# Deeper gather and split lookahead, a rescheduled final group, and smaller DMA scratch in the DLRM interaction and MLP kernel

A Trainium2 kernel in raw Bass, reviewed for correctness before it was run.

## The reference

~~~python
import numpy as np
import jax
import jax.numpy as jnp
def _softmax(x, axis=-1):
    return jax.nn.softmax(x, axis=axis)
def _gelu(x):
    return jax.nn.gelu(x, approximate=True)
def _silu(x):
    return jax.nn.silu(x)
def _sigmoid(x):
    return jax.nn.sigmoid(x)
def _layernorm(x, axis=-1, eps=1e-05):
    m = jnp.mean(x, axis=axis, keepdims=True)
    v = jnp.var(x, axis=axis, keepdims=True)
    return (x - m) / jnp.sqrt(v + eps)
def _scatter_add(tgt, idx, src, axis=0):
    return tgt.at[idx].add(src)
def _segment_sum(src, seg, n):
    return jax.ops.segment_sum(src, seg, n)
kernel_name = 'mk_dlrm_tower_d1_rec_r8_b8615d'
def setup_inputs(seed: int=0):
    np.random.seed(seed)
    _w = jnp.asarray
    def _rec_inputs():
        import jax
        import jax.numpy as jnp
        _tk = jax.random.key(seed)
        ids = jnp.stack([jax.random.randint(jax.random.fold_in(_tk, 200 + f), (2048,), 0, v, jnp.int32) for f, v in enumerate([1250, 12500, 1250, 12500, 125000, 1250, 1000, 1250, 12500, 1250, 12500, 12500, 1250, 12500, 1000, 12500, 12500, 1000, 1250, 1250, 1000, 1000, 1250, 1250, 1250, 1250])], axis=1)
        tbl_0 = 0.05 * jax.random.normal(jax.random.fold_in(_tk, 500 + 0), (1250, 128), jnp.float32)
        tbl_1 = 0.05 * jax.random.normal(jax.random.fold_in(_tk, 500 + 1), (12500, 128), jnp.float32)
        tbl_2 = 0.05 * jax.random.normal(jax.random.fold_in(_tk, 500 + 2), (1250, 128), jnp.float32)
        tbl_3 = 0.05 * jax.random.normal(jax.random.fold_in(_tk, 500 + 3), (12500, 128), jnp.float32)
        tbl_4 = 0.05 * jax.random.normal(jax.random.fold_in(_tk, 500 + 4), (125000, 128), jnp.float32)
        tbl_5 = 0.05 * jax.random.normal(jax.random.fold_in(_tk, 500 + 5), (1250, 128), jnp.float32)
        tbl_6 = 0.05 * jax.random.normal(jax.random.fold_in(_tk, 500 + 6), (1000, 128), jnp.float32)
        tbl_7 = 0.05 * jax.random.normal(jax.random.fold_in(_tk, 500 + 7), (1250, 128), jnp.float32)
        tbl_8 = 0.05 * jax.random.normal(jax.random.fold_in(_tk, 500 + 8), (12500, 128), jnp.float32)
        tbl_9 = 0.05 * jax.random.normal(jax.random.fold_in(_tk, 500 + 9), (1250, 128), jnp.float32)
        tbl_10 = 0.05 * jax.random.normal(jax.random.fold_in(_tk, 500 + 10), (12500, 128), jnp.float32)
        tbl_11 = 0.05 * jax.random.normal(jax.random.fold_in(_tk, 500 + 11), (12500, 128), jnp.float32)
        tbl_12 = 0.05 * jax.random.normal(jax.random.fold_in(_tk, 500 + 12), (1250, 128), jnp.float32)
        tbl_13 = 0.05 * jax.random.normal(jax.random.fold_in(_tk, 500 + 13), (12500, 128), jnp.float32)
        tbl_14 = 0.05 * jax.random.normal(jax.random.fold_in(_tk, 500 + 14), (1000, 128), jnp.float32)
        tbl_15 = 0.05 * jax.random.normal(jax.random.fold_in(_tk, 500 + 15), (12500, 128), jnp.float32)
        tbl_16 = 0.05 * jax.random.normal(jax.random.fold_in(_tk, 500 + 16), (12500, 128), jnp.float32)
        tbl_17 = 0.05 * jax.random.normal(jax.random.fold_in(_tk, 500 + 17), (1000, 128), jnp.float32)
        tbl_18 = 0.05 * jax.random.normal(jax.random.fold_in(_tk, 500 + 18), (1250, 128), jnp.float32)
        tbl_19 = 0.05 * jax.random.normal(jax.random.fold_in(_tk, 500 + 19), (1250, 128), jnp.float32)
        tbl_20 = 0.05 * jax.random.normal(jax.random.fold_in(_tk, 500 + 20), (1000, 128), jnp.float32)
        tbl_21 = 0.05 * jax.random.normal(jax.random.fold_in(_tk, 500 + 21), (1000, 128), jnp.float32)
        tbl_22 = 0.05 * jax.random.normal(jax.random.fold_in(_tk, 500 + 22), (1250, 128), jnp.float32)
        tbl_23 = 0.05 * jax.random.normal(jax.random.fold_in(_tk, 500 + 23), (1250, 128), jnp.float32)
        tbl_24 = 0.05 * jax.random.normal(jax.random.fold_in(_tk, 500 + 24), (1250, 128), jnp.float32)
        tbl_25 = 0.05 * jax.random.normal(jax.random.fold_in(_tk, 500 + 25), (1250, 128), jnp.float32)
        _rk = jax.random.fold_in(_tk, 7)
        r_bottom_output = -0.000520686 + 1.00062 * jax.random.normal(jax.random.fold_in(_rk, 101), (2048, 128), jnp.float32)
        W_top1 = 0.0456912 * jax.random.normal(jax.random.fold_in(_tk, 801), (479, 512), jnp.float32)
        W_top2 = 0.0441942 * jax.random.normal(jax.random.fold_in(_tk, 802), (512, 256), jnp.float32)
        W_top3 = 0.0625 * jax.random.normal(jax.random.fold_in(_tk, 803), (256, 1), jnp.float32)
        b_top1 = jnp.zeros((512,), jnp.float32)
        b_top2 = jnp.zeros((256,), jnp.float32)
        return (r_bottom_output, ids, tbl_0, tbl_1, tbl_2, tbl_3, tbl_4, tbl_5, tbl_6, tbl_7, tbl_8, tbl_9, tbl_10, tbl_11, tbl_12, tbl_13, tbl_14, tbl_15, tbl_16, tbl_17, tbl_18, tbl_19, tbl_20, tbl_21, tbl_22, tbl_23, tbl_24, tbl_25, W_top1, b_top1, W_top2, b_top2, W_top3)
    r_bottom_output, ids, tbl_0, tbl_1, tbl_2, tbl_3, tbl_4, tbl_5, tbl_6, tbl_7, tbl_8, tbl_9, tbl_10, tbl_11, tbl_12, tbl_13, tbl_14, tbl_15, tbl_16, tbl_17, tbl_18, tbl_19, tbl_20, tbl_21, tbl_22, tbl_23, tbl_24, tbl_25, W_top1, b_top1, W_top2, b_top2, W_top3 = _rec_inputs()
    def _L0_rec_setup():
        import jax, jax.numpy as jnp
        import numpy as np
        NUM_FEATURES = 27
        _TRIU_I, _TRIU_J = np.triu_indices(NUM_FEATURES, k=1)
        key = jax.random.key(seed)
        k1, k2 = jax.random.split(key)
        bottom_output = jax.random.normal(k1, (2048, 128), dtype=jnp.float32)
        embeddings = jax.random.normal(k2, (2048, 26, 128), dtype=jnp.float32)
        return {'bottom_output': bottom_output, 'embeddings': embeddings}
    _L0_rec_all = _L0_rec_setup()
    _L0_rec_in = {k: v for k, v in _L0_rec_all.items() if k in ()}
    del _L0_rec_all
    return {'r_bottom_output': r_bottom_output, 'ids': ids, 'tbl_0': tbl_0, 'tbl_1': tbl_1, 'tbl_2': tbl_2, 'tbl_3': tbl_3, 'tbl_4': tbl_4, 'tbl_5': tbl_5, 'tbl_6': tbl_6, 'tbl_7': tbl_7, 'tbl_8': tbl_8, 'tbl_9': tbl_9, 'tbl_10': tbl_10, 'tbl_11': tbl_11, 'tbl_12': tbl_12, 'tbl_13': tbl_13, 'tbl_14': tbl_14, 'tbl_15': tbl_15, 'tbl_16': tbl_16, 'tbl_17': tbl_17, 'tbl_18': tbl_18, 'tbl_19': tbl_19, 'tbl_20': tbl_20, 'tbl_21': tbl_21, 'tbl_22': tbl_22, 'tbl_23': tbl_23, 'tbl_24': tbl_24, 'tbl_25': tbl_25, 'W_top1': W_top1, 'b_top1': b_top1, 'W_top2': W_top2, 'b_top2': b_top2, 'W_top3': W_top3}
def reference(r_bottom_output, ids, tbl_0, tbl_1, tbl_2, tbl_3, tbl_4, tbl_5, tbl_6, tbl_7, tbl_8, tbl_9, tbl_10, tbl_11, tbl_12, tbl_13, tbl_14, tbl_15, tbl_16, tbl_17, tbl_18, tbl_19, tbl_20, tbl_21, tbl_22, tbl_23, tbl_24, tbl_25, W_top1, b_top1, W_top2, b_top2, W_top3):
    import jax
    import jax.numpy as jnp
    def _L0_rec_ref(bottom_output, embeddings):
        import jax, jax.numpy as jnp
        import numpy as np
        NUM_FEATURES = 27
        _TRIU_I, _TRIU_J = np.triu_indices(NUM_FEATURES, k=1)
        all_emb = jnp.concatenate([bottom_output[:, None, :], embeddings], axis=1)
        gram = jnp.einsum('bfd,bgd->bfg', all_emb, all_emb)
        return gram[:, _TRIU_I, _TRIU_J]
    e = jnp.stack([tbl_0[ids[:, 0]], tbl_1[ids[:, 1]], tbl_2[ids[:, 2]], tbl_3[ids[:, 3]], tbl_4[ids[:, 4]], tbl_5[ids[:, 5]], tbl_6[ids[:, 6]], tbl_7[ids[:, 7]], tbl_8[ids[:, 8]], tbl_9[ids[:, 9]], tbl_10[ids[:, 10]], tbl_11[ids[:, 11]], tbl_12[ids[:, 12]], tbl_13[ids[:, 13]], tbl_14[ids[:, 14]], tbl_15[ids[:, 15]], tbl_16[ids[:, 16]], tbl_17[ids[:, 17]], tbl_18[ids[:, 18]], tbl_19[ids[:, 19]], tbl_20[ids[:, 20]], tbl_21[ids[:, 21]], tbl_22[ids[:, 22]], tbl_23[ids[:, 23]], tbl_24[ids[:, 24]], tbl_25[ids[:, 25]]], axis=1)
    z = _L0_rec_ref(r_bottom_output, e)
    z = z.reshape(z.shape[0], -1)
    h = jnp.concatenate([z, r_bottom_output], axis=1)
    h = jnp.maximum(h @ W_top1 + b_top1, 0.0)
    h = jnp.maximum(h @ W_top2 + b_top2, 0.0)
    y = h @ W_top3
    return y
_drawn_inputs = setup_inputs
def setup_inputs(seed=0):
    import zlib
    import numpy as np
    out = dict(_drawn_inputs(seed))
    spreads = {'b_top1': (0.0, 0.1), 'b_top2': (0.0, 0.1)}
    factors = {}
    for name, (base, spread) in spreads.items():
        noise = np.random.default_rng([zlib.crc32(name.encode()), seed]).standard_normal(out[name].shape)
        drawn = base * np.exp(spread * noise) if base else spread * noise
        out[name] = jnp.asarray(drawn.astype(out[name].dtype))
    for name, factor in factors.items():
        out[name] = (out[name] * factor).astype(out[name].dtype)
    return out
~~~

## The kernel before

This version passed the check below.

~~~python
import concourse.bass as bass
import numpy as np
from concourse import mybir
from contextlib import ExitStack
P = 128
BATCH = 2048
TILES = BATCH // P
D = 128
TABLES = 26
SLOTS = TABLES + 1
PAD = 32
NG = SLOTS - 1
HALF = SLOTS // 2
PAIRS = SLOTS * (SLOTS - 1) // 2
N1, N2 = 512, 256
C1 = N1 // P
PARTS = 2
ALWAYS = 16
SOMETIMES = 4
HOT = TABLES - ALWAYS
HOT_BASE = HOT - SOMETIMES
FOUR = 4
BLOCKS = P // PAD
TILE_COLUMNS = BLOCKS * (1 + ALWAYS // FOUR)
BOTTOM_SLOT = ALWAYS + SOMETIMES
ROWS = 128
RING = 3
TURNED = 2
EARLY = 4
XTILES = 4
WIDE = 2 * P
STAGES = 5
ONEHOTS = 5
BOTTOMS = 6
PIECE_MAX = 4
RUNS = 2
GROUPS_PER_BANK = 16
CHUNKS = [min(P, PAIRS - P * c) for c in range(-(-PAIRS // P))]
GROUPS = TILES // 2
HOTS = [HOT_BASE] + [HOT] * (GROUPS - 1)
FIRST = [sum(HOTS[:n]) for n in range(GROUPS + 1)]
LOOKUPS = [(n, u) for n in range(GROUPS) for u in range(HOTS[n])]
UNITS = []
for _t in range(TILES):
    if HOTS[_t // 2] == HOT_BASE:
        UNITS.append((_t, None))
    UNITS += [(_t, _j) for _j in range(BLOCKS)]
UNITS_OF = {b: [n for n, (t, j) in enumerate(UNITS) if BLOCKS * t + (j or 0) == b] for b in range(TILES * BLOCKS)}
JOBS = [(2 * m, 2 * m + 1) for m in range(GROUPS - 1)] + [(TILES - 2,), (TILES - 1,)]
JOB_OF = {t: (g, tiles.index(t)) for g, tiles in enumerate(JOBS) for t in tiles}
def hot_slot(u):
    return BOTTOM_SLOT + 1 + u if u < HOT_BASE else ALWAYS + u - HOT_BASE
def pieces(chunks):
    count = -(-chunks // PIECE_MAX)
    return [-(-chunks * h // count) for h in range(count + 1)]
def pick(rows):
    order = sorted(range(TABLES), key=lambda f: (rows[f], f))
    return order[:HOT], sorted(order[HOT:])
def features(hot, gathered):
    return [1 + f for f in gathered + hot[HOT_BASE:]] + [0] + [1 + f for f in hot[:HOT_BASE]]
def pair_row(a, b):
    f, g = min(a, b), max(a, b)
    return f * SLOTS - f * (f + 1) // 2 + g - f - 1
def folded_pairs():
    out = []
    for e in range(HALF, HALF + PAIRS):
        r, c = e // NG, e % NG
        if c >= HALF - r:
            out.append((HALF - r, c + 1))
        else:
            out.append((HALF + r, HALF + 1 + r + c))
    return out
def build(nc, table, rows_in, hot_ids, hot_tables, bottom_t, w1, b1, w2, row_vecs, out):
    fp32, fp32r, i16, i32 = mybir.dt.float32, mybir.dt.float32r, mybir.dt.int16, mybir.dt.int32
    ALU = mybir.AluOpType
    ACT = mybir.ActivationFunctionType
    HC = [t.shape[1] // D for t in hot_tables]
    HC_MAX = max(HC)
    PIECE = [pieces(c) for c in HC]
    FIRST_PIECE = [sum(len(p) - 1 for p in PIECE[:u]) for u in range(HOT + 1)]
    PIECE_OF = [(u, h) for u in range(HOT) for h in range(len(PIECE[u]) - 1)]
    ASKED = [(i, u, h) for i, (n, u) in enumerate(LOOKUPS) for h in range(len(PIECE[u]) - 1)]
    ASKED_AT = {(i, h): p for p, (i, u, h) in enumerate(ASKED)}
    PRODUCTS = [[PARTS * sum(HC[:u]) for u in range(h + 1)] for h in HOTS]
    SLICES = RUNS * BLOCKS * 2
    with ExitStack() as ctx:
        def sb(name, shape, dt=fp32):
            return ctx.enter_context(nc.sbuf_tensor(name, shape, dt))
        def ps(name, shape, dt=fp32):
            return ctx.enter_context(nc.psum_tensor(name, shape, dt))
        def sem(name):
            return ctx.enter_context(nc.semaphore(name))
        ident = sb("ident", [P, P])
        rows_sb = sb("rows_sb", [P, (TILES + 1) * TILE_COLUMNS], i32)
        idx = rows_sb[:, 0:TILES * TILE_COLUMNS]
        X = sb("X", [P, RING, BLOCKS, D])
        planes = sb("planes", [P, TURNED, BLOCKS, 2, D], i16)
        turned = sb("turned", [P, TURNED, 2 * BLOCKS, P], i16)
        XT = sb("XT", [P, XTILES, P, SLOTS])
        ids_wide = sb("ids_wide", [ROWS, HOT, WIDE], i16)
        row_number = sb("row_number", [P, HC_MAX], i16)
        row_value = sb("row_value", [P, HC_MAX])
        stage_sb = sb("stage_sb", [ROWS, STAGES * PIECE_MAX * D])
        stage = [stage_sb[:, PIECE_MAX * D * s:PIECE_MAX * D * (s + 1)] for s in range(STAGES)]
        tab = [sb(f"tab{u}", [ROWS, PARTS, HC[u] * D], fp32r) for u in range(HOT)]
        onehot = [sb(f"onehot{s}", [ROWS, PIECE_MAX, WIDE], fp32r) for s in range(ONEHOTS)]
        bottomT = sb("bottomT", [P, BOTTOMS, P])
        Z = sb("Z", [P, NG, PAD])
        folded = sb("folded", [P, HALF + 1, NG])
        fill_mask = sb("fill_mask", [P, HALF - 1, HALF - 1])
        w1_sb = sb("w1_sb", [P, len(CHUNKS) + 1, N1])
        w2_sb = sb("w2_sb", [P, C1, N2])
        b1_sb = sb("b1_sb", [P, C1])
        vec_sb = sb("vec_sb", [P, 2, N2])
        h1T = stage_sb[:, 0:C1 * 2 * P].rearrange("p (c s) -> p c s", c=C1)
        zt_at = [C1 * 2 * P + len(CHUNKS) * 2 * P * s for s in range(3)]
        ZT = [stage_sb[:, zt_at[s]:zt_at[s + 1]].rearrange("p (c t s) -> p c t s", t=2, s=P) for s in range(2)]
        h2 = sb("h2", [P, N2])
        y = sb("y", [P, TILES])
        xt_ps = ps("xt_ps", [P, 512])
        gram_ps = ps("gram_ps", [P, 2, 512])
        hot_ps = [ps(f"hot_ps{b}", [P, 512]) for b in range(2)]
        zt_ps = ps("zt_ps", [P, 512])
        h2_ps = ps("h2_ps", [P, 512])
        h1_ps = ps("h1_ps", [P, 512])
        rows_loaded = sem("rows_loaded")
        idx_ready = sem("idx_ready")
        gathered = [sem(f"gathered{g}") for g in range(RING)]
        ids_low_in = sem("ids_low_in")
        ids_high_in = sem("ids_high_in")
        stage_in = [sem(f"stage_in{s}") for s in range(STAGES)]
        bottom_in = [sem(f"bottom_in{s}") for s in range(BOTTOMS // 2)]
        w1_in = sem("w1_in")
        w2_in = sem("w2_in")
        b1_in = sem("b1_in")
        vecs_in = sem("vecs_in")
        ident_zero = sem("ident_zero")
        ident_ready = sem("ident_ready")
        mask_ones = sem("mask_ones")
        mask_ready = sem("mask_ready")
        rows_counted = sem("rows_counted")
        row_values = sem("row_values")
        pads_zero = sem("pads_zero")
        part0 = sem("part0")
        part1 = sem("part1")
        onehot_ready = sem("onehot_ready")
        piece_used = sem("piece_used")
        hot_full = sem("hot_full")
        hot_placed = sem("hot_placed")
        bottom_placed = sem("bottom_placed")
        planes_ready = sem("planes_ready")
        turned_in = [sem(f"turned_in{s}") for s in range(TURNED)]
        xt_moved = sem("xt_moved")
        gram_full = sem("gram_full")
        z_ready = sem("z_ready")
        folded_high = sem("folded_high")
        folded_all = sem("folded_all")
        zt_full = sem("zt_full")
        zt_moved = sem("zt_moved")
        h1_full = sem("h1_full")
        h1_moved = sem("h1_moved")
        h2_full = sem("h2_full")
        h2_moved = sem("h2_moved")
        prod_done = sem("prod_done")
        y_out = sem("y_out")
        block = ctx.enter_context(nc.Block())
        def wait(eng, s, value):
            if value > 0:
                eng.wait_ge(s, value)
        def h1_bank(g, c):
            if g < len(JOBS) - 1:
                return h1_ps[:, 2 * P * (c % 2):2 * P * (c % 2) + P * len(JOBS[g])]
            return (h1_ps, xt_ps, hot_ps[0], hot_ps[1])[c][:, 0:P]
        def slice_of(b, begin=0, end=RUNS):
            n = b // (2 * BLOCKS) + 1
            if n == GROUPS:
                return n, 0, 0
            at = RUNS * (b % (2 * BLOCKS))
            return n, PRODUCTS[n][-1] * (at + begin) // SLICES, PRODUCTS[n][-1] * (at + end) // SLICES
        def ended(b):
            n, low, high = slice_of(b)
            return [FIRST[n] + u for u in range(HOTS[n % GROUPS]) if low < PRODUCTS[n % GROUPS][u + 1] <= high]
        def pieces_ended(b):
            n, low, high = slice_of(b)
            return [ASKED_AT[FIRST[n] + u, h] for u in range(HOTS[n % GROUPS]) for h in range(len(PIECE[u]) - 1)
                    if low < PRODUCTS[n % GROUPS][u] + PARTS * PIECE[u][h + 1] <= high]
        def is_last(p):
            i, u, h = ASKED[p]
            return h == len(PIECE[u]) - 2
        def wait_bottom(eng, t):
            eng.wait_ge(bottom_in[t // 2 % 3], 16 * (t // BOTTOMS + 1))
        @block.sync
        def _(sp):
            LOW = HOT // 2
            def turn(n):
                sp.wait_ge(planes_ready, n + 1)
                wait(sp, xt_moved, n - TURNED + 1)
                sp.dma_start_transpose(turned[:, n % TURNED, :, :], planes[:, n % TURNED, :, :, :].rearrange("p k h d -> p (k h d)")
                                       ).then_inc(turned_in[n % TURNED], 16)
            def load_low_ids(n):
                if n > 0:
                    sp.wait_ge(onehot_ready, ASKED_AT[FIRST[n - 1] + LOW, 0])
                sp.dma_start(ids_wide[:, 0:LOW, :], hot_ids[n:n + 1, 0:LOW, :].to_broadcast([ROWS, LOW, WIDE])
                             ).then_inc(ids_low_in, 16)
            def load_high_ids(n):
                wait(sp, onehot_ready, ASKED_AT[FIRST[n], 0])
                sp.dma_start(ids_wide[:, LOW:HOTS[n], :],
                             hot_ids[n:n + 1, LOW:HOTS[n], :].to_broadcast([ROWS, HOTS[n] - LOW, WIDE])
                             ).then_inc(ids_high_in, 16)
            def load_piece(q):
                u, h = PIECE_OF[q]
                begin, end = PIECE[u][h], PIECE[u][h + 1]
                wait(sp, part1, q - STAGES + 1)
                sp.dma_start(stage[q % STAGES][:, 0:D * (end - begin)], hot_tables[u][:, D * begin:D * end]
                             ).then_inc(stage_in[q % STAGES], 16)
            def load_bottom(k):
                slot = k % (BOTTOMS // 2)
                if k >= BOTTOMS // 2:
                    sp.wait_ge(h1_full, C1 * (k - BOTTOMS // 2 + 1))
                    sp.wait_ge(bottom_placed, 2 * (k - BOTTOMS // 2 + 1))
                sp.dma_start(bottomT[:, 2 * slot:2 * slot + 2, :], bottom_t[:, 2 * k:2 * k + 2, :]
                             ).then_inc(bottom_in[slot], 16)
            sp.dma_start(rows_sb[:], rows_in).then_inc(rows_loaded, 16)
            load_piece(0)
            load_low_ids(0)
            for q in range(1, STAGES):
                load_piece(q)
            load_high_ids(0)
            for q in range(STAGES, FIRST_PIECE[HOT_BASE]):
                load_piece(q)
            sp.dma_start(b1_sb[:], b1).then_inc(b1_in, 16)
            load_bottom(0)
            load_low_ids(1)
            turn(0)
            turn(1)
            load_high_ids(1)
            for q in range(FIRST_PIECE[HOT_BASE], FIRST_PIECE[HOT_BASE + 1]):
                load_piece(q)
            for b in range(1, EARLY):
                for n in UNITS_OF[b]:
                    turn(n)
                for q in range(FIRST_PIECE[HOT_BASE + b], FIRST_PIECE[HOT_BASE + b + 1]):
                    load_piece(q)
            load_bottom(1)
            load_bottom(2)
            sp.dma_start(w1_sb[:], w1).then_inc(w1_in, 16)
            sp.dma_start(w2_sb[:], w2).then_inc(w2_in, 16)
            sp.dma_start(vec_sb[:], row_vecs.to_broadcast([P, 2, N2])).then_inc(vecs_in, 16)
            for b in range(EARLY, TILES * BLOCKS):
                for n in UNITS_OF[b]:
                    turn(n)
                n = b // (2 * BLOCKS)
                if b % (2 * BLOCKS) == 0 and 2 <= n + 1 < GROUPS:
                    load_low_ids(n + 1)
                if b % (2 * BLOCKS) == 2 and 2 <= n + 1 < GROUPS:
                    load_high_ids(n + 1)
                if b % (2 * BLOCKS) == 3 and BOTTOMS // 2 <= n + 1 < GROUPS:
                    load_bottom(n + 1)
            sp.wait_ge(prod_done, TILES)
            sp.dma_start(out, y[:]).then_inc(y_out, 16)
            sp.wait_ge(y_out, 16)
        @block.gpsimd
        def _(pool):
            pool.memset(ident[:], 0.0).then_inc(ident_zero, 1)
            pool.wait_ge(ident_zero, 1)
            pool.affine_select(out=ident[:], in_=ident[:], compare_op=ALU.not_equal, fill=1.0, base=0,
                               pattern=[[-1, P]], channel_multiplier=1).then_inc(ident_ready, 1)
            pool.iota(row_number[:], pattern=[[ROWS, HC_MAX]], base=0, channel_multiplier=1
                      ).then_inc(rows_counted, 1)
            pool.memset(fill_mask[:], 1.0).then_inc(mask_ones, 1)
            pool.wait_ge(mask_ones, 1)
            pool.affine_select(out=fill_mask[:], in_=fill_mask[:], compare_op=ALU.is_ge, fill=0.0,
                               base=HALF - 2, pattern=[[-1, HALF - 1], [-1, HALF - 1]], channel_multiplier=0
                               ).then_inc(mask_ready, 1)
            pool.wait_ge(idx_ready, 1)
            for n, (t, j) in enumerate(UNITS):
                wait(pool, planes_ready, n - RING + 1)
                for k in range(FOUR):
                    column = TILE_COLUMNS * t + (k if j is None else BLOCKS + FOUR * j + k)
                    pool.indirect_dma_start(X[:, n % RING, k, :], None, table,
                                            bass.IndirectOffsetOnAxis(idx[:, column:column + 1], 0)
                                            ).then_inc(gathered[n % RING], 16)
        @block.tensor
        def _(pe):
            def gram(b, run):
                t, j = b // BLOCKS, b % BLOCKS
                if run == 0:
                    pe.wait_ge(xt_moved, UNITS_OF[b][-1] + 1)
                    if j == 0:
                        pe.wait_ge(hot_placed, FIRST[t // 2 + 1])
                        pe.wait_ge(bottom_placed, t + 1)
                        wait(pe, z_ready, t)
                count = PAD // RUNS
                for pos in range(PAD * j + count * run, PAD * j + count * (run + 1)):
                    group, q = pos // 4, pos % 4
                    at = NG * (group % GROUPS_PER_BANK)
                    sample = XT[:, t % XTILES, pos, :]
                    mm = pe.matmul(gram_ps[PAD * q:PAD * q + SLOTS, group // GROUPS_PER_BANK, at:at + NG],
                                   sample, sample[:, 1:SLOTS], start=True, stop=True)
                if run == RUNS - 1:
                    mm.then_inc(gram_full, 1)
            def lookups(n, begin, end):
                for at in range(begin, end):
                    u = sum(1 for p in PRODUCTS[n][1:] if p <= at)
                    i = FIRST[n] + u
                    c, part = (at - PRODUCTS[n][u]) // PARTS, (at - PRODUCTS[n][u]) % PARTS
                    if at == PRODUCTS[n][u]:
                        wait(pe, hot_placed, i - 1)
                    h = sum(1 for begin in PIECE[u][1:] if begin <= c)
                    p = ASKED_AT[i, h]
                    if part == 0 and c == PIECE[u][h]:
                        if n < 2:
                            pe.wait_ge(part0, FIRST_PIECE[u] + h + 1)
                            pe.wait_ge(part1, FIRST_PIECE[u] + h + 1)
                        pe.wait_ge(onehot_ready, p + 1)
                    mm = pe.matmul(hot_ps[i % 2][:, 0:WIDE], tab[u][:, part, D * c:D * (c + 1)],
                                   onehot[p % ONEHOTS][:, c - PIECE[u][h], :],
                                   start=(c == 0 and part == 0), stop=(c == HC[u] - 1 and part == PARTS - 1))
                    if at + 1 == PRODUCTS[n][u + 1]:
                        mm.then_inc(hot_full, 1)
                    elif part == PARTS - 1 and c + 1 == PIECE[u][h + 1]:
                        mm.then_inc(piece_used, 1)
            def lookup_run(b, run):
                n, low, high = slice_of(b, run, run + 1)
                lookups(n, low, high)
            def z_transposes(t):
                pe.wait_ge(folded_all, t + 1)
                wait(pe, zt_moved, t)
                pairs = folded[:].rearrange("p r c -> p (r c)")[:, HALF:HALF + PAIRS]
                for c, k in enumerate(CHUNKS):
                    mm = pe.transpose(zt_ps[0:k, P * c:P * (c + 1)], pairs[:, P * c:P * c + k], ident[:])
                mm.then_inc(zt_full, 1)
            def layer1(g, c):
                tiles = JOBS[g]
                count = len(tiles)
                if c == 0:
                    if g == 0:
                        pe.wait_ge(w1_in, 16)
                    pe.wait_ge(zt_moved, tiles[-1] + 1)
                    wait_bottom(pe, tiles[0])
                if g == len(JOBS) - 1:
                    pe.wait_ge(h1_moved, C1 * g)
                    pe.wait_ge(xt_moved, len(UNITS))
                    pe.wait_ge(hot_placed, len(LOOKUPS))
                elif c % 2 == 0:
                    wait(pe, h1_moved, C1 * g + c)
                bottom = tiles[0] % BOTTOMS
                pe.matmul(h1_bank(g, c), w1_sb[:, len(CHUNKS), P * c:P * (c + 1)],
                          bottomT[:, bottom:bottom + count, :], start=True, stop=False)
                for j, k in enumerate(CHUNKS):
                    mm = pe.matmul(h1_bank(g, c), w1_sb[0:k, j, P * c:P * (c + 1)],
                                   ZT[g % 2][0:k, j, 0:count, :], start=False, stop=(j == len(CHUNKS) - 1))
                mm.then_inc(h1_full, 1)
            def layer2(t):
                g = JOB_OF[t][0]
                if t == 0:
                    pe.wait_ge(w2_in, 16)
                wait(pe, h2_moved, t)
                for c in range(C1):
                    pe.wait_ge(h1_moved, C1 * g + c + 1)
                    mm = pe.matmul(h2_ps[:, 0:N2], h1T[:, c, P * (t % 2):P * (t % 2 + 1)], w2_sb[:, c, :],
                                   start=(c == 0), stop=(c == C1 - 1))
                mm.then_inc(h2_full, 1)
            def mlp(t, j):
                g = t // 2 - 1
                if j == 1 and t > 0:
                    z_transposes(t - 1)
                if t == TILES - 1 and j >= 2:
                    layer1(len(JOBS) - 2, 2 * (j - 2))
                    layer1(len(JOBS) - 2, 2 * (j - 2) + 1)
                if g >= 0:
                    if t % 2 == 0 and j >= 2:
                        layer1(g, j - 2)
                    if t % 2 == 1 and j < 2:
                        layer1(g, j + 2)
                    if t % 2 == 1 and j >= 2:
                        layer2(2 * g + j - 2)
            def step(b):
                lookup_run(b, 0)
                gram(b, 0)
                for run in range(1, RUNS):
                    lookup_run(b, run)
                    gram(b, run)
                mlp(b // BLOCKS, b % BLOCKS)
            pe.wait_ge(ident_ready, 1)
            pe.wait_ge(pads_zero, 2)
            for u in range(HOT_BASE):
                lookups(0, PRODUCTS[0][u], PRODUCTS[0][u + 1])
            for b in range(TILES * BLOCKS):
                step(b)
            z_transposes(TILES - 1)
            layer2(TILES - 2)
            for c in range(C1):
                layer1(len(JOBS) - 1, c)
            layer2(TILES - 1)
        def move_xt(eng, copy, n):
            t, j = UNITS[n]
            words = XT[:].bitcast(i16).rearrange("d t s (f h) -> d t s f h", h=2)
            eng.wait_ge(turned_in[n % TURNED], 16 * (n // TURNED + 1))
            if j is None:
                wait(eng, gram_full, BLOCKS * (t - XTILES + 1))
                for h in range(2):
                    moved = copy(words[:, t % XTILES, :, ALWAYS:ALWAYS + SOMETIMES, h].rearrange("d (k s) f -> d k s f", k=FOUR),
                                 turned[:, n % TURNED, h::2, :].rearrange("d k (s f) -> d k s f", f=FOUR))
            else:
                wait(eng, gram_full, BLOCKS * (t - XTILES) + j + 1)
                for h in range(2):
                    moved = copy(words[:, t % XTILES, PAD * j:PAD * (j + 1), 0:ALWAYS, h].rearrange("d s (k f) -> d s k f", f=FOUR),
                                 turned[:, n % TURNED, h::2, :].rearrange("d k (s f) -> d s k f", f=FOUR))
            moved.then_inc(xt_moved, 1)
        @block.vector
        def _(dve):
            def one_hot(p):
                if p >= len(ASKED):
                    return
                i, u, h = ASKED[p]
                n = LOOKUPS[i][0]
                if u == 0 and h == 0:
                    dve.wait_ge(ids_low_in, 16 * (n + 1))
                if u == HOT // 2 and h == 0:
                    dve.wait_ge(ids_high_in, 16 * (n + 1))
                before = p - ONEHOTS
                if before >= 0 and is_last(before):
                    dve.wait_ge(hot_full, ASKED[before][0] + 1)
                elif before >= 0:
                    dve.wait_ge(piece_used, sum(1 for k in range(before + 1) if not is_last(k)))
                for c in range(PIECE[u][h], PIECE[u][h + 1]):
                    compared = dve.tensor_scalar(onehot[p % ONEHOTS][:, c - PIECE[u][h], :], ids_wide[:, u, :],
                                                 row_value[:, c:c + 1], None, ALU.is_equal)
                compared.then_inc(onehot_ready, 1)
            def z_transpose(t):
                dve.wait_ge(gram_full, BLOCKS * (t + 1))
                wait(dve, folded_all, t)
                dve.transpose(Z[:].rearrange("p g (b m) -> p g b m", b=2),
                              gram_ps[:, :, 0:NG * GROUPS_PER_BANK].rearrange("p b (m g) -> p g b m", g=NG)
                              ).then_inc(z_ready, 1)
            def fold(t):
                dve.wait_ge(z_ready, t + 1)
                wait(dve, zt_full, t)
                dve.tensor_copy(folded[:], Z[:, :, HALF::-1].rearrange("p g f -> p f g")).then_inc(folded_high, 1)
                dve.wait_ge(folded_high, t + 1)
                first = PAD * (HALF - 1) + HALF + 1 + PAD + 1
                low = Z[:].rearrange("p g f -> p (g f)")[:, first:first + (PAD + 1) * (HALF - 1)]
                dve.copy_predicated(folded[:, 1:HALF, 0:HALF - 1], fill_mask[:].bitcast(i32),
                                    low.rearrange("p (r c) -> p r c", c=PAD + 1)[:, :, 0:HALF - 1]
                                    ).then_inc(folded_all, 1)
            def move_zt(t):
                g, at = JOB_OF[t]
                dve.wait_ge(zt_full, t + 1)
                wait(dve, h1_full, C1 * (g - 1))
                dve.tensor_copy(ZT[g % 2][:, :, at, :],
                                zt_ps[:, 0:len(CHUNKS) * P].rearrange("p (c s) -> p c s", s=P)).then_inc(zt_moved, 1)
            def layer3(t):
                if t == 0:
                    dve.wait_ge(vecs_in, 16)
                dve.wait_ge(h2_full, t + 1)
                wait(dve, prod_done, t)
                dve.tensor_tensor(h2[:], h2_ps[:, 0:N2], vec_sb[:, 0, :], ALU.add).then_inc(h2_moved, 1)
                dve.wait_ge(h2_moved, t + 1)
                dve.scalar_tensor_tensor(h2[:], h2[:], 0.0, vec_sb[:, 1, :], ALU.max, ALU.mult,
                                         accum_out=y[:, t:t + 1]).then_inc(prod_done, 1)
            def split_second(q):
                u, h = PIECE_OF[q]
                at = slice(D * PIECE[u][h], D * PIECE[u][h + 1])
                dve.wait_ge(part0, q + 1)
                dve.tensor_tensor(tab[u][:, 1, at], stage[q % STAGES][:, 0:at.stop - at.start], tab[u][:, 0, at],
                                  ALU.subtract).then_inc(part1, 1)
            def step(b):
                t, j = b // BLOCKS, b % BLOCKS
                if j == 0 and t > 0:
                    z_transpose(t - 1)
                if j == 2 and t > 0:
                    move_zt(t - 1)
                for p in pieces_ended(b):
                    one_hot(p + ONEHOTS)
                if j == 0 and t > 0:
                    fold(t - 1)
                if b < SOMETIMES:
                    u = HOT_BASE + b
                    for q in range(FIRST_PIECE[u], FIRST_PIECE[u + 1]):
                        split_second(q)
                if t >= 3 and t % 2 == 1 and j == 3:
                    layer3(t - 3)
                if t >= 4 and t % 2 == 0 and j == 0:
                    layer3(t - 3)
            dve.wait_ge(rows_loaded, 16)
            chunks = idx.rearrange("p (t c) -> p t c", t=TILES)
            starts = rows_sb[:, TILES * TILE_COLUMNS:].rearrange("p (t c) -> p t c", t=1)
            dve.tensor_tensor(chunks, chunks, starts.to_broadcast([P, TILES, TILE_COLUMNS]), ALU.add
                              ).then_inc(idx_ready, 1)
            dve.memset(gram_ps[:], 0.0).then_inc(pads_zero, 1)
            dve.memset(zt_ps[:], 0.0).then_inc(pads_zero, 1)
            dve.wait_ge(rows_counted, 1)
            dve.tensor_copy(row_value[:], row_number[:]).then_inc(row_values, 1)
            dve.wait_ge(row_values, 1)
            for q in range(FIRST_PIECE[HOT_BASE]):
                split_second(q)
                one_hot(q)
            dve.wait_ge(mask_ready, 1)
            for p in range(FIRST_PIECE[HOT_BASE], FIRST_PIECE[HOT_BASE] + ONEHOTS):
                one_hot(p)
            for b in range(TILES * BLOCKS):
                step(b)
            z_transpose(TILES - 1)
            fold(TILES - 1)
            layer3(TILES - 3)
            move_zt(TILES - 1)
            layer3(TILES - 2)
            layer3(TILES - 1)
        @block.scalar
        def _(act):
            def moves(b):
                for n in UNITS_OF.get(b, []):
                    move_xt(act, nc.scalar.copy, n)
            def split_words(b):
                for n in UNITS_OF.get(b, []):
                    act.wait_ge(gathered[n % RING], 16 * FOUR * (n // RING + 1))
                    if n >= TURNED:
                        act.wait_ge(turned_in[n % TURNED], 16 * (n // TURNED))
                    act.copy(planes[:, n % TURNED, :, :, :],
                             X[:, n % RING, :, :].bitcast(i16).rearrange("p k (d h) -> p k h d", h=2)
                             ).then_inc(planes_ready, 1)
            def place_hot(i):
                n, u = LOOKUPS[i]
                at = 2 * n % XTILES
                act.wait_ge(hot_full, i + 1)
                wait(act, gram_full, 2 * BLOCKS * (n - 1))
                act.copy(XT[:, at:at + 2, :, hot_slot(u)], hot_ps[i % 2][:, 0:WIDE].rearrange("d (t s) -> d t s", t=2)
                         ).then_inc(hot_placed, 1)
            def place_bottom(t):
                if t == TILES:
                    return
                wait(act, gram_full, BLOCKS * (t - XTILES + 1))
                wait_bottom(act, t)
                act.copy(XT[:, t % XTILES, :, BOTTOM_SLOT].rearrange("d (g q) -> d g q", q=4),
                         bottomT[:, t % BOTTOMS, :].rearrange("d (q g) -> d g q", q=4)).then_inc(bottom_placed, 1)
            def relu(g, c):
                tiles = JOBS[g]
                act.wait_ge(h1_full, C1 * g + (c + 1 if g == len(JOBS) - 1 else c - c % 2 + 2))
                if c == 0:
                    wait(act, h2_full, tiles[0] if len(tiles) == 2 else tiles[0] - 1)
                if g == 0 and c == 0:
                    act.wait_ge(part1, FIRST_PIECE[HOT])
                at = P * (tiles[0] % 2)
                act.activation(h1T[:, c, at:at + P * len(tiles)], h1_bank(g, c), ACT.Relu,
                               bias=b1_sb[:, c:c + 1]).then_inc(h1_moved, 1)
            def split_first(q):
                u, h = PIECE_OF[q]
                at = slice(D * PIECE[u][h], D * PIECE[u][h + 1])
                act.wait_ge(stage_in[q % STAGES], 16 * (q // STAGES + 1))
                act.copy(tab[u][:, 0, at], stage[q % STAGES][:, 0:at.stop - at.start]).then_inc(part0, 1)
            def relus(t, j):
                g = t // 2 - 1
                if g >= 0 and t % 2 == 1 and j == 0:
                    relu(g, 0)
                    relu(g, 1)
                if g >= 0 and t % 2 == 1 and j == 2:
                    relu(g, 2)
                    relu(g, 3)
            def step(b):
                t, j = b // BLOCKS, b % BLOCKS
                relus(t, j)
                moves(b + 1)
                for i in ended(b):
                    place_hot(i)
                if j == 2:
                    place_bottom(t + 1)
                split_words(b + 2)
                if b < SOMETIMES:
                    u = HOT_BASE + b
                    for q in range(FIRST_PIECE[u], FIRST_PIECE[u + 1]):
                        split_first(q)
                if t == TILES - 1 and j >= 2:
                    relu(len(JOBS) - 2, 2 * (j - 2))
                    relu(len(JOBS) - 2, 2 * (j - 2) + 1)
            for u in range(HOT_BASE):
                for q in range(FIRST_PIECE[u], FIRST_PIECE[u + 1]):
                    split_first(q)
                if u > 0:
                    place_hot(u - 1)
                if u == HOT_BASE - 2:
                    split_words(0)
            place_hot(HOT_BASE - 1)
            moves(0)
            split_words(1)
            act.wait_ge(b1_in, 16)
            place_bottom(0)
            for b in range(TILES * BLOCKS):
                step(b)
            for c in range(C1):
                relu(len(JOBS) - 1, c)
def kernel(**inputs):
    import numpy as _np
    import concourse.bacc as _bacc
    from concourse import mybir as _mybir
    from concourse.bass_utils import run_bass_kernel_spmd as _run
    tables = [_np.asarray(inputs[f"tbl_{f}"]) for f in range(TABLES)]
    hot, rest = pick([t.shape[0] for t in tables])
    ids = _np.asarray(inputs["ids"])
    pos = _np.arange(P)
    lane = PAD * (pos % 4) + pos // 4
    sample = lane[None, :] * TILES + _np.arange(TILES)[:, None]
    listed = rest + hot[HOT_BASE:]
    starts = _np.cumsum([0] + [tables[f].shape[0] for f in listed])[:-1].astype(_np.int32)
    wanted = ids[sample][:, :, listed].reshape(TILES, BLOCKS, PAD, TILE_COLUMNS // BLOCKS, FOUR)
    always = wanted[:, :, :, :-1].transpose(2, 4, 0, 1, 3).reshape(P, TILES, ALWAYS)
    extra = wanted[:, :, :, -1].transpose(2, 3, 0, 1).reshape(P, TILES, BLOCKS)
    columns = _np.concatenate([extra, always], axis=2).reshape(P, TILES * TILE_COLUMNS)
    lists = starts.reshape(TILE_COLUMNS // BLOCKS, FOUR).T
    lists = _np.concatenate([_np.repeat(lists[:, -1:], BLOCKS, axis=1), _np.tile(lists[:, :-1], (1, BLOCKS))], axis=1)
    starts = _np.tile(lists, (PAD, 1))
    hot_ids = ids[sample][:, :, hot].reshape(GROUPS, WIDE, HOT).transpose(0, 2, 1).astype(_np.int16)
    feature = features(hot, rest)
    pairs = [pair_row(feature[a], feature[b]) for a, b in folded_pairs()]
    order = pairs + [0] * (P * len(CHUNKS) - PAIRS) + [PAIRS + d for d in range(D)]
    w1 = _np.asarray(inputs["W_top1"])[order].reshape(len(CHUNKS) + 1, P, N1).transpose(1, 0, 2)
    host = {
        "table": _np.concatenate([tables[f] for f in listed], axis=0),
        "rows": _np.concatenate([columns, starts], axis=1),
        "hot_ids": hot_ids,
        "bottom_t": _np.asarray(inputs["r_bottom_output"]).reshape(P, TILES, D).transpose(2, 1, 0),
        "w1": w1,
        "b1": _np.asarray(inputs["b_top1"]).reshape(C1, P).T,
        "w2": _np.asarray(inputs["W_top2"]).reshape(C1, P, N2).transpose(1, 0, 2),
        "vecs": _np.stack([_np.asarray(inputs["b_top2"]), _np.asarray(inputs["W_top3"])[:, 0]])[None],
    }
    for u, f in enumerate(hot):
        padded = _np.pad(tables[f], ((0, -tables[f].shape[0] % ROWS), (0, 0)))
        host[f"hot{u}"] = padded.reshape(-1, ROWS, D).transpose(1, 0, 2).reshape(ROWS, -1)
    nc = _bacc.Bacc("TRN2", target_bir_lowering=False, num_devices=1, dynamic_dma_scratch_size=4096)
    arrays, dram = {}, {}
    for name, a in host.items():
        a = _np.ascontiguousarray(a)
        arrays[f"in_{name}_dram"] = a
        dram[name] = nc.dram_tensor(f"in_{name}_dram", a.shape, _mybir.dt.from_np(a.dtype), kind="ExternalInput").ap()
    out = nc.dram_tensor("out_0_dram", (P, TILES), _mybir.dt.float32, kind="ExternalOutput").ap()
    build(nc, dram["table"], dram["rows"], dram["hot_ids"], [dram[f"hot{u}"] for u in range(HOT)],
          dram["bottom_t"], dram["w1"], dram["b1"], dram["w2"], dram["vecs"], out)
    r = _run(nc, [arrays], core_ids=[0])
    return _np.asarray(r.results[0]["out_0_dram"]).reshape(BATCH, 1)
~~~

## The change

The change lets the gathered-row pipeline run further ahead. `X` gets four ring slots instead of three, paid for by halving the dynamic DMA scratch, and ScalarE splits words three blocks ahead (`AHEAD = 3`) instead of two. The last group, which has no lookups left, gets its own TensorE schedule (`last_step`) so that layer 1, layer 2 and the ReLUs of the final tiles interleave with the remaining gram blocks and shorten the tail. The late hot-table splits are now expressed as a per-step share of `LATE_PIECES`, and the third-layer work on VectorE moves earlier.

~~~diff
--- before.py
+++ after.py
@@ -23,22 +23,26 @@
 BLOCKS = P // PAD
 TILE_COLUMNS = BLOCKS * (1 + ALWAYS // FOUR)
 BOTTOM_SLOT = ALWAYS + SOMETIMES
 ROWS = 128
-RING = 3
+RING = 4
 TURNED = 2
+AHEAD = 3
 EARLY = 4
 XTILES = 4
 WIDE = 2 * P
 STAGES = 5
 ONEHOTS = 5
 BOTTOMS = 6
 PIECE_MAX = 4
 RUNS = 2
+SPLIT_STEPS = 4
 GROUPS_PER_BANK = 16
 CHUNKS = [min(P, PAIRS - P * c) for c in range(-(-PAIRS // P))]
 GROUPS = TILES // 2
+LAST = 2 * BLOCKS * (GROUPS - 1)
 HOTS = [HOT_BASE] + [HOT] * (GROUPS - 1)
+LATE = HOTS.index(HOT)
 FIRST = [sum(HOTS[:n]) for n in range(GROUPS + 1)]
 LOOKUPS = [(n, u) for n in range(GROUPS) for u in range(HOTS[n])]
 UNITS = []
 for _t in range(TILES):
@@ -80,8 +84,10 @@
     FIRST_PIECE = [sum(len(p) - 1 for p in PIECE[:u]) for u in range(HOT + 1)]
     PIECE_OF = [(u, h) for u in range(HOT) for h in range(len(PIECE[u]) - 1)]
     ASKED = [(i, u, h) for i, (n, u) in enumerate(LOOKUPS) for h in range(len(PIECE[u]) - 1)]
     ASKED_AT = {(i, h): p for p, (i, u, h) in enumerate(ASKED)}
+    LATE_PIECES = list(range(FIRST_PIECE[HOT_BASE], FIRST_PIECE[HOT]))
+    PER_STEP = -(-len(LATE_PIECES) // SPLIT_STEPS)
     PRODUCTS = [[PARTS * sum(HC[:u]) for u in range(h + 1)] for h in HOTS]
     SLICES = RUNS * BLOCKS * 2
     with ExitStack() as ctx:
         def sb(name, shape, dt=fp32):
@@ -308,9 +314,9 @@
                         wait(pe, hot_placed, i - 1)
                     h = sum(1 for begin in PIECE[u][1:] if begin <= c)
                     p = ASKED_AT[i, h]
                     if part == 0 and c == PIECE[u][h]:
-                        if n < 2:
+                        if n <= LATE:
                             pe.wait_ge(part0, FIRST_PIECE[u] + h + 1)
                             pe.wait_ge(part1, FIRST_PIECE[u] + h + 1)
                         pe.wait_ge(onehot_ready, p + 1)
                     mm = pe.matmul(hot_ps[i % 2][:, 0:WIDE], tab[u][:, part, D * c:D * (c + 1)],
@@ -364,11 +370,8 @@
             def mlp(t, j):
                 g = t // 2 - 1
                 if j == 1 and t > 0:
                     z_transposes(t - 1)
-                if t == TILES - 1 and j >= 2:
-                    layer1(len(JOBS) - 2, 2 * (j - 2))
-                    layer1(len(JOBS) - 2, 2 * (j - 2) + 1)
                 if g >= 0:
                     if t % 2 == 0 and j >= 2:
                         layer1(g, j - 2)
                     if t % 2 == 1 and j < 2:
@@ -381,16 +384,43 @@
                 for run in range(1, RUNS):
                     lookup_run(b, run)
                     gram(b, run)
                 mlp(b // BLOCKS, b % BLOCKS)
+            def last_step(b):
+                j = b % BLOCKS
+                if b < TILES * BLOCKS - BLOCKS:
+                    gram_block(b)
+                    mlp(b // BLOCKS, j)
+                if b == TILES * BLOCKS - BLOCKS:
+                    gram_block(b)
+                    layer1(len(JOBS) - 3, 2)
+                    layer1(len(JOBS) - 3, 3)
+                if b == TILES * BLOCKS - BLOCKS + 1:
+                    gram_block(b)
+                    z_transposes(TILES - 2)
+                    layer2(TILES - 4)
+                if b == TILES * BLOCKS - BLOCKS + 2:
+                    gram_block(b)
+                    layer1(len(JOBS) - 2, 0)
+                    layer1(len(JOBS) - 2, 1)
+                    layer1(len(JOBS) - 2, 2)
+                    layer1(len(JOBS) - 2, 3)
+                    layer2(TILES - 3)
+                if b == TILES * BLOCKS - 1:
+                    layer2(TILES - 2)
+                    gram_block(b)
+            def gram_block(b):
+                for run in range(RUNS):
+                    gram(b, run)
             pe.wait_ge(ident_ready, 1)
             pe.wait_ge(pads_zero, 2)
             for u in range(HOT_BASE):
                 lookups(0, PRODUCTS[0][u], PRODUCTS[0][u + 1])
-            for b in range(TILES * BLOCKS):
+            for b in range(LAST):
                 step(b)
+            for b in range(LAST, TILES * BLOCKS):
+                last_step(b)
             z_transposes(TILES - 1)
-            layer2(TILES - 2)
             for c in range(C1):
                 layer1(len(JOBS) - 1, c)
             layer2(TILES - 1)
         def move_xt(eng, copy, n):
@@ -446,8 +476,10 @@
                                     ).then_inc(folded_all, 1)
             def move_zt(t):
                 g, at = JOB_OF[t]
                 dve.wait_ge(zt_full, t + 1)
+                if t == 0:
+                    dve.wait_ge(part1, FIRST_PIECE[HOT])
                 wait(dve, h1_full, C1 * (g - 1))
                 dve.tensor_copy(ZT[g % 2][:, :, at, :],
                                 zt_ps[:, 0:len(CHUNKS) * P].rearrange("p (c s) -> p c s", s=P)).then_inc(zt_moved, 1)
             def layer3(t):
@@ -470,18 +502,21 @@
                 if j == 0 and t > 0:
                     z_transpose(t - 1)
                 if j == 2 and t > 0:
                     move_zt(t - 1)
-                for p in pieces_ended(b):
+                freed = pieces_ended(b)
+                for p in freed[:1]:
+                    one_hot(p + ONEHOTS)
+                if t >= 3 and t % 2 == 1 and j == 3 and t < TILES - 1:
+                    layer3(t - 3)
+                if t == TILES - 1 and j >= 2:
+                    layer3(t - 5 + j)
+                for p in freed[1:]:
                     one_hot(p + ONEHOTS)
                 if j == 0 and t > 0:
                     fold(t - 1)
-                if b < SOMETIMES:
-                    u = HOT_BASE + b
-                    for q in range(FIRST_PIECE[u], FIRST_PIECE[u + 1]):
-                        split_second(q)
-                if t >= 3 and t % 2 == 1 and j == 3:
-                    layer3(t - 3)
+                for q in LATE_PIECES[PER_STEP * b:PER_STEP * (b + 1)]:
+                    split_second(q)
                 if t >= 4 and t % 2 == 0 and j == 0:
                     layer3(t - 3)
             dve.wait_ge(rows_loaded, 16)
             chunks = idx.rearrange("p (t c) -> p t c", t=TILES)
@@ -500,13 +535,12 @@
             for p in range(FIRST_PIECE[HOT_BASE], FIRST_PIECE[HOT_BASE] + ONEHOTS):
                 one_hot(p)
             for b in range(TILES * BLOCKS):
                 step(b)
+            layer3(TILES - 2)
             z_transpose(TILES - 1)
             fold(TILES - 1)
-            layer3(TILES - 3)
             move_zt(TILES - 1)
-            layer3(TILES - 2)
             layer3(TILES - 1)
         @block.scalar
         def _(act):
             def moves(b):
@@ -553,27 +587,31 @@
                 g = t // 2 - 1
                 if g >= 0 and t % 2 == 1 and j == 0:
                     relu(g, 0)
                     relu(g, 1)
-                if g >= 0 and t % 2 == 1 and j == 2:
+                if g >= 0 and t % 2 == 1 and j == (1 if t == TILES - 1 else 2):
                     relu(g, 2)
                     relu(g, 3)
             def step(b):
                 t, j = b // BLOCKS, b % BLOCKS
                 relus(t, j)
+                if b == TILES * BLOCKS - 2:
+                    relu(len(JOBS) - 2, 0)
+                    relu(len(JOBS) - 2, 1)
                 moves(b + 1)
+                if b == TILES * BLOCKS - 2:
+                    relu(len(JOBS) - 2, 2)
+                    relu(len(JOBS) - 2, 3)
                 for i in ended(b):
                     place_hot(i)
                 if j == 2:
                     place_bottom(t + 1)
-                split_words(b + 2)
-                if b < SOMETIMES:
-                    u = HOT_BASE + b
-                    for q in range(FIRST_PIECE[u], FIRST_PIECE[u + 1]):
-                        split_first(q)
-                if t == TILES - 1 and j >= 2:
-                    relu(len(JOBS) - 2, 2 * (j - 2))
-                    relu(len(JOBS) - 2, 2 * (j - 2) + 1)
+                if b < TILES * BLOCKS - 1 - AHEAD:
+                    split_words(b + AHEAD)
+                if b == TILES * BLOCKS - 3:
+                    split_words(b + 2)
+                for q in LATE_PIECES[PER_STEP * b:PER_STEP * (b + 1)]:
+                    split_first(q)
             for u in range(HOT_BASE):
                 for q in range(FIRST_PIECE[u], FIRST_PIECE[u + 1]):
                     split_first(q)
                 if u > 0:
@@ -581,9 +619,10 @@
                 if u == HOT_BASE - 2:
                     split_words(0)
             place_hot(HOT_BASE - 1)
             moves(0)
-            split_words(1)
+            for b in range(1, AHEAD):
+                split_words(b)
             act.wait_ge(b1_in, 16)
             place_bottom(0)
             for b in range(TILES * BLOCKS):
                 step(b)
@@ -626,9 +665,9 @@
     }
     for u, f in enumerate(hot):
         padded = _np.pad(tables[f], ((0, -tables[f].shape[0] % ROWS), (0, 0)))
         host[f"hot{u}"] = padded.reshape(-1, ROWS, D).transpose(1, 0, 2).reshape(ROWS, -1)
-    nc = _bacc.Bacc("TRN2", target_bir_lowering=False, num_devices=1, dynamic_dma_scratch_size=4096)
+    nc = _bacc.Bacc("TRN2", target_bir_lowering=False, num_devices=1, dynamic_dma_scratch_size=2048)
     arrays, dram = {}, {}
     for name, a in host.items():
         a = _np.ascontiguousarray(a)
         arrays[f"in_{name}_dram"] = a
~~~

## The check

The check is the build for the chip, then a run in the instruction-level simulator with its race detector on. The run must end, and the outputs must be finite and agree with the reference within bounds. The ways it can end:

A. it passes
B. a data race: two accesses to the same memory (SBUF, PSUM or DRAM) that nothing orders, a PSUM bank conflict among them
C. a semaphore race: a wait that different increments can meet, or an increment or clear that is not ordered with a wait and can change what the wait sees
D. deadlock or hang: instructions wait on each other for ever, whether the build finds the cycle, the simulator stops, or the run times out
E. NaN or inf turns up in an output or on the way
F. wrong values: finite, but they differ from the reference by more than the check allows
G. a read of memory that was never written or still holds another tile's data, or an access out of bounds
H. the build refuses the kernel: no space, an operand or instruction that the hardware rules do not allow, or a check of the builder such as low-precision accumulation
I. the chip stops the program with an error

## The review, before the run

**Sizes.** The hot tables are five of 1000 rows and five of 1250. So `HC` is 8×5 and 10×5, with 2 and 3 pieces each, and `FIRST_PIECE` is 0,2,4,6,8,10,13,16,19,22,25. `LATE_PIECES` is 13..24 and `PER_STEP` is 3, so steps 0 to 3 split the same pieces as before. `LATE` is 1, so `n <= LATE` equals the old `n < 2`.

**SBUF.** `X` grows by 2048 bytes per partition and the scratch shrinks by 2048. The total stays near 227.5 kB of 229,376 bytes. The smaller scratch carries slight risk.

**X ring.** The gather into slot `n % RING` waits for `planes_ready` at n-3, which means unit n-4 has been split. `gathered` has one semaphore per slot. Safe.

**split_words coverage.** The preamble does blocks 0, 1, 2. Steps 0..59 do 3..62, and step 61 does 63. Each block is split once.

**Tail.**
- Layer 1 of job 7 waits `zt_moved` 15, supplied by `move_zt(14)` at step 62.
- `relu(7,0)` waits `h2_full` 13, so `layer2(12)` has finished with that half of `h1T`.
- `layer2(13)` needs `h2_moved` 13 from `layer3(12)` at DVE step 62. `layer2(14)` needs `layer3(13)` at step 63.
- `move_zt(15)` waits `h1_full` 28 before rewriting `ZT[0]`.
- No cycle or lost ordering found here.

**stage_sb aliasing.** `move_zt(0)` now waits `part1` 25, which is reached by step 3. Safe.

**Least trusted place: ScalarE's new lookahead at block 4.** Tiles 0 and 1 have an extra unit. Block 3 is unit 4, and block 4 is units 5 and 6. At step 1 ScalarE runs, in order:
1. `moves(2)`
2. `place_hot`
3. `split_words(4)`
4. `split_first` of pieces 16, 17, 18

In `split_words(4)`, unit 6 executes `act.wait_ge(turned_in[n % TURNED], 16 * (n // TURNED))`, which is `turned_in[0] >= 48`. Turns 0 and 2 give 32, so `turn(4)` must complete. With single-unit blocks the required turn belongs to a block already moved. Here it belongs to block 3, and only blocks up to 2 have been moved.

On the sync engine, which the diff leaves alone, `turn(4)` sits at iteration 3 of `for b in range(1, EARLY)`. Before it come piece loads 16..18 (iteration 1) and 19..21 (iteration 2). `load_piece(21)` executes `wait(sp, part1, q - STAGES + 1)`, so it needs `part1 >= 17`.

The 17th `part1` increment is `split_second(16)`, which runs `dve.wait_ge(part0, q + 1)`, so `part0 >= 17`. When ScalarE reaches `split_words(4)`, `part0` is 13 from the preamble plus 3 from step 0, which is 16. The 17th is `split_first(16)`, placed after `split_words(4)` in that same step.

The cycle is closed:
- ScalarE (unit 6) waits for `turn(4)`.
- The sync engine is held at `load_piece(21)`.
- VectorE cannot perform `split_second(16)`.
- That needs `split_first(16)`, which is behind ScalarE's own wait.

Each engine runs its stream in order, and no other instruction increments `turned_in[0]`, `part1` or `part0`.

**Is the wait really reached?** `moves(2)` needs `turn(3)`, which is behind `load_piece(18)` and `part1 >= 14`. Step 0 supplies that. `place_hot(7)` needs only one-hots up to p=16, already made in the preamble. Unit 5 needs `turned_in[1] >= 32`, from turns 1 and 3. So ScalarE does get to unit 6 and stops there.

The old code reached `split_words(4)` at step 2, after `split_first(16..18)` and after `moves(3)`, so it had no such cycle.

**Numerics.** Arithmetic and layouts are unchanged.

Chances: A 3, B 2, C 1, D 91, E 0, F 1, G 0, H 2, I 0.

Forecast: D

## The result

The version deadlocked.

~~~text
DeadlockException: Deadlock detected!
simulate(): machine quiescent with 17 timeline(s) still parked — deadlock:
  core 0 I-109: parked on SemWait { wait: SyncWait { sync_type: semaphore, id: 128, ant_name: Some("part1"), wait_mode: sem_ge_imm, wait_value: Some(17), wait_reg: None }, receive_overhead_ns: 0 }
  core 0 I-1541: parked on SemWait { wait: SyncWait { sync_type: semaphore, id: 132, ant_name: Some("hot_placed"), wait_mode: sem_ge_imm, wait_value: Some(9), wait_reg: None }, receive_overhead_ns: 12 }
  core 0 I-489: parked on SemWait { wait: SyncWait { sync_type: semaphore, id: 134, ant_name: Some("planes_ready"), wait_mode: sem_ge_imm, wait_value: Some(7), wait_reg: None }, receive_overhead_ns: 8 }
  core 0 I-5643: parked on SemWait { wait: SyncWait { sync_type: semaphore, id: 127, ant_name: Some("part0"), wait_mode: sem_ge_imm, wait_value: Some(17), wait_reg: None }, receive_overhead_ns: 7 }
  core 0 I-5645: parked on DeviceAcquire { device: Engine { engine: DVE, component: WAIT_STAGE }, role: OTHER, parts: DeviceParts { mask: 65535, mode: 0 } }
  core 0 I-5647: parked on DeviceAcquire { device: Engine { engine: DVE, component: WAIT_STAGE }, role: OTHER, parts: DeviceParts { mask: 65535, mode: 0 } }
  core 0 I-5649: parked on DeviceAcquire { device: Engine { engine: DVE, component: WAIT_STAGE }, role: OTHER, parts: DeviceParts { mask: 65535, mode: 0 } }
  core 0 I-6762: parked on SemWait { wait: SyncWait { sync_type: semaphore, id: 135, ant_name: Some("turned_in0"), wait_mode: sem_ge_imm, wait_value: Some(48), wait_reg: None }, receive_overhead_ns: 8 }
  core 0 I-6764: parked on DeviceAcquire { device: Engine { engine: Activation, component: WAIT_STAGE }, role: OTHER, parts: DeviceParts { mask: 65535, mode: 0 } }
  core 0 I-6766: parked on DeviceAcquire { device: Engine { engine: Activation, component: WAIT_STAGE }, role: OTHER, parts: DeviceParts { mask: 65535, mode: 0 } }
  core 0 I-6768: parked on DeviceAcquire { device: Engine { engine: Activation, component: WAIT_STAGE }, role: OTHER, parts: DeviceParts { mask: 65535, mode: 0 } }
  core 0 I-6770: parked on DeviceAcquire { device: Engine { engine: Activation, component: WAIT_STAGE }, role: OTHER, parts: DeviceParts { mask: 65535, mode: 0 } }
  core 0 I-6771: parked on DeviceAcquire { device: Engine { engine: Activation, component: WAIT_STAGE }, role: OTHER, parts: DeviceParts { mask: 65535, mode: 0 } }
  core 0 I-6773: parked on DeviceAcquire { device: Engine { engine: Activation, component: WAIT_STAGE }, role: OTHER, parts: DeviceParts { mask: 65535, mode: 0 } }
[cut]
~~~

## The repair

A later version passed the same check. Against the failing version:

~~~diff
--- before.py
+++ after.py
@@ -605,12 +605,12 @@
                     place_hot(i)
                 if j == 2:
                     place_bottom(t + 1)
+                for q in LATE_PIECES[PER_STEP * b:PER_STEP * (b + 1)]:
+                    split_first(q)
                 if b < TILES * BLOCKS - 1 - AHEAD:
                     split_words(b + AHEAD)
                 if b == TILES * BLOCKS - 3:
                     split_words(b + 2)
-                for q in LATE_PIECES[PER_STEP * b:PER_STEP * (b + 1)]:
-                    split_first(q)
             for u in range(HOT_BASE):
                 for q in range(FIRST_PIECE[u], FIRST_PIECE[u + 1]):
                     split_first(q)
~~~

## Which parts matter

Each of these was run through the same check:

- only the part of the repair at lines 608 to 608 (from `if b < TILES * BLOCKS - 1 - AHEAD:`) of the failing version: failed with a data race ("RaceCondition: Single-core race (core 0) / WRITE(tab6) without proper synchronization with prior op WRITE(tab6) which is Activation instruction #32, but this WRITE is only synchronized with Activation instructions through #28. / Prior Instruction I-6744 : ACT TensorCopy wait:S[stage_in3]>=48 out=[dt.float32r@tab6_set:[[2560, 128], [1, 512]]] in=[dt.float32@stage_sb_set+1536:[[2560, 128], [1, 512]]]  update:S[part0]++1")
- only the part of the repair at lines 612 to 613 (from `for q in LATE_PIECES[PER_STEP * b:PER_STEP * (b + 1)]:`) of the failing version: deadlocked, as before

## Why

**The fault.** In ScalarE's `step`, `split_words(b + AHEAD)` stands before the `split_first` loop over `LATE_PIECES`. With `AHEAD = 3`, the split of block 4 moves from step 2 to step 1. There it waits on a transpose that itself depends on a `split_first` call later in the same step.

**ScalarE, step 1, in code order:** `moves(2)`, `place_hot(7)`, `split_words(4)`, then `split_first` of pieces 16, 17 and 18. Block 4 holds units 5 and 6, because tiles 0 and 1 each carry an extra unit. For unit 6 the line `act.wait_ge(turned_in[n % TURNED], 16 * (n // TURNED))` becomes `turned_in0 >= 48`, so it needs `turn(0)`, `turn(2)` and `turn(4)`. By then `part0` is 13 from the preamble plus 3 from step 0, which is 16.

**Sync engine, in code order:** iteration 2 of `range(1, EARLY)` issues pieces 19 to 21, and iteration 3 issues `turn(4)`. For piece 21, `wait(sp, part1, q - STAGES + 1)` is `part1 >= 17`. This holder of `turn(4)` is parked in front of it.

**VectorE, step 1:** the 17th `part1` increment is `split_second(16)`, which waits for `part0 >= 17`. The 17th `part0` increment is `split_first(16)`, behind ScalarE's own wait. The cycle is closed.

**The message fits number for number:**
- `part1` 17 is the sync engine at piece 21.
- `part0` 17 is VectorE at `split_second(16)`.
- `turned_in0` 48 is ScalarE at unit 6.
- `planes_ready` 7 is GpSimd at unit 10 (`n - RING + 1` with `RING = 4`), a bystander waiting for unit 6.
- `hot_placed` 9 is TensorE at lookup 10, which starts at product 64 inside block 2's share (45 to 67). It needs `place_hot(8)`, which belongs to ScalarE step 2. Also a bystander.

**The repair** moves the `split_first` loop in front of `split_words`. In step 1, `part0` then reaches 19 before the wait. VectorE can raise `part1` to 19, pieces 19 to 21 load, and `turn(4)` is issued.

The same move also undoes a second knot of the same shape. At step 2, `split_words(5)` (unit 7) needs `turn(5)`. That turn stands after `load_piece(24)`, which needs `part1 >= 20`, and so `split_first(19)`. No run reached this one; it is read from the code.

This is a cure: it changes program order, and the whole repair passed with the race detector on.

**The two halves are one move, and neither stands alone.** With only the insertion, every late piece is split twice. The race names a second write of `tab6` after the write that waited on `stage_in3` >= 48. That wait is `split_first(13)`, since 13 % 5 is 3 and 16·(13 // 5 + 1) is 48. Piece 13 belongs to step 0, before the place of the cycle, so that run does not test whether the cycle is gone.

With only the removal, no late `split_first` is left, and the run deadlocked. Its message is not printed. By reading, `part0` never passes 13, a missing producer rather than the original cycle.

The TensorE tail, the moved `layer3` calls, the new wait in `move_zt`, `RING = 4` and the smaller scratch were all kept by the repair, and none of them is a link of the cycle. `AHEAD = 3` was kept too, so being kept does not by itself clear a part. Going back to a lookahead of two with the rest of the change kept was not run; the version before had that lookahead with the same order of `split_words` and `split_first`, and passed.

## On a chip

It would hang on a chip too, though this was not run there: the waits form a cycle in the code itself. "Debugging Trainium Hangs" lists an unsatisfiable set of semaphore waits as a cause of a kernel hang, and the PSUM page describes the ScalarE and VectorE queues as strict FIFO, so no later `split_first` could overtake the stuck wait.

## The review in hindsight

The review was right, and named the exact wait values the tool printed for the three engines of the cycle: `turned_in[0] >= 48`, `part1 >= 17` and `part0 >= 17`. The deciding step was to leave the changed engine and read the unchanged sync stream. There `turn(4)` stands behind `load_piece(21)`, and from it the chain leads back through `split_second(16)` to `split_first(16)` in the same ScalarE step. Checking that `moves(2)`, `place_hot(7)` and unit 5 all get through first showed that the wait is really reached.

One flaw is real but small. The review says "With single-unit blocks the required turn belongs to a block already moved." In the steps of the loop that holds only where the block before is single-unit as well. Block 5 is single-unit, yet its unit 7 needs `turn(5)`, which belongs to block 4, while step 2 has moved only up to block 3. So a second cycle of the same shape waits at step 2, and the review did not list it. A repair that treated block 4 alone as special would have left it in place.

## What to carry to other kernels

When a change raises a lookahead, list for each engine the code order of the moved call and of every increment that stands after it, in the same step or a later one. Then follow the moved call's waits through the other engines' streams, the unchanged ones included, until they end at an increment already made or come back to one still ahead. Do it with real numbers at the start of the loop, where irregular items, such as a block with two units, shift the count. When a loop is moved, insertion and removal belong together: here the one alone gave a race and the other alone a deadlock.
